# Differential attention layer followed by top-2 routed gated expert feed-forward network

A Trainium2 kernel in raw Bass, and a series of changes to it. Each change is traced through the code, then its result is given.

`attention_block` runs 8 batches of 48 unit steps each on five engine streams: SP moves data by DMA, Pool does the rotary work and the scatters, PE the matmuls, ACT the exponentials and PSUM copies, and DVE the maxima, mixing and scaling. The steps are software-pipelined, and the tail of a batch (`ctxT`, group norm, output projection, residual, layer norm, routing) runs inside the next batch's steps through the single PSUM tensor `tail`. Its rows live in one SBUF buffer, `x1`, which SP loads, DVE normalises, SP stores to `x1_dram` and Pool scatters by expert slot into `xs_dram`. `plan_block` turns the expert counts into tile tables, `expert_block` runs 72 tiles of 128 rows with two alternating buffers, and `combine_block` gathers two expert rows per token and normalises the sum. Counting semaphores order the streams, so most waits name a total over batches, tasks or tiles.

## The inputs

The reference program's inputs, by name, type and shape:

~~~text
L0_attn_x: float32 [8, 512, 512]
L0_attn_Wq: float32 [512, 1024]
L0_attn_Wk: float32 [512, 256]
L0_attn_Wv: float32 [512, 256]
L0_attn_Wo: float32 [1024, 512]
L0_attn_lambda_q1: float32 [32]
L0_attn_lambda_k1: float32 [32]
L0_attn_lambda_q2: float32 [32]
L0_attn_lambda_k2: float32 [32]
L0_attn_gn_w: float32 [1024]
L0_attn_gn_b: float32 [1024]
L0_ffn_gate_w: float32 [8, 512]
L0_ffn_w_gate: float32 [8, 512, 352]
L0_ffn_w_up: float32 [8, 512, 352]
L0_ffn_w_down: float32 [8, 352, 512]
~~~

## The kernel

This version passes the check below. Parts that the changes do not touch are left out, as marked.

~~~python
from contextlib import ExitStack
import math
import numpy as np
import concourse.bass as bass
from concourse import mybir
F32 = mybir.dt.float32
F32R = mybir.dt.float32r
BF16 = mybir.dt.bfloat16
I32 = mybir.dt.int32
U32 = mybir.dt.uint32
ALU = mybir.AluOpType
ACT = mybir.ActivationFunctionType
AX = mybir.AxisListType.X
P = 128
B, T, D = 8, 512, 512
H, KV, DH = 16, 4, 32
HD = 2 * DH
RK = H // KV
NT = T // P
DC = D // P
FC = H * HD // P
CQ = RK * HD + 2 * HD
NG = 2 * RK + 2
E, TOPK, I = 8, 2, 352
N = B * T
R = N + P
MT = (TOPK * N + E * (P - 1)) // P + 1
MT += MT % 2
EPS = 1e-5
LAMBDA_INIT = 0.8 - 0.6 * math.exp(-0.3 * 0)
NEG = -3.0e38
UNITS = [(0, (0, 1)), (0, (2, 3)), (1, (0, 1)), (1, (2, 3))] + [(i, (h,)) for i in (2, 3) for h in range(RK)]
NU = len(UNITS)
UB = NU * KV
assert UB % 6 == 0
PREP = {0: [("proj", 0)], 1: [("proj", 1)], 2: [("proj", 2)], 3: [("proj", 3)],
        4: [("stack", 0)], 5: [("stack", 1), ("stack", 2)], 6: [("stack", 3)], 7: [("stack", 4), ("stack", 5)],
        8: [("stack", 6)], 9: [("stack", 7)], 10: [("stack", 8)], 11: [("stack", 9)]}
PREP_ORDER = [x for s in range(NU) for x in PREP[s]]
PREP_N = len(PREP_ORDER)
PREP_LEAD = 2 * NT + NG
TAIL_PE = {c + 1: [("ctxT", c)] for c in range(FC)}
TAIL_PE[11] = [("gn", 0)]
OP0 = 20
for _i in range(NT):
    for _q in range(4):
        TAIL_PE[OP0 + 4 * _i + _q] = [("oproj", _i, _q)]
TAIL_PE[OP0 + 20] = [("xT", 0)]
# ... lines 49 to 53 left out
TAIL_ORDER = [("ctxT", c) for c in range(FC)] + [("gn", 0)] + [("oproj", i) for i in range(NT)] \
    + [("xT", i) for i in range(NT)] + [("logits", 0), ("rank", 0)]
TAIL_N = len(TAIL_ORDER)
def layer_kernel(nc, x, xT_d, wqkv_d, wo_d, lam_d, gnw_d, gnb_d, gate_d, wg_d, wu_d, wd_d,
                 rope_cos_d, rope_sin_d, ident_d, identb_d, maskb_d, tri_d, avg_d, small_d, plan_d, out):
    x1_dram = nc.dram_tensor("x1_rows", [N, D], F32, kind="Internal").ap()
    xs_dram = nc.dram_tensor("expert_in_rows", [E * R, D], F32, kind="Internal").ap()
    ys_dram = nc.dram_tensor("expert_out_rows", [MT * P, D], F32, kind="Internal").ap()
    with ExitStack() as keep:
        def sbk(name, shape, dt=F32):
            return keep.enter_context(nc.sbuf_tensor(name, shape, dt))
        ident = sbk("ident", [P, P])
        ones = sbk("ones", [P, P])
        slots = sbk("slots", [P, N // P, TOPK], U32)
        wts = sbk("wts", [P, N // P, TOPK])
        msum = sbk("msum", [P, E])
        exp_tab = sbk("exp_tab", [1, MT], I32)
        row_tab = sbk("row_tab", [1, MT], I32)
        out_slots = sbk("out_slots", [P, N // P, TOPK], U32)
        attention_block(nc, x, xT_d, wqkv_d, wo_d, lam_d, gnw_d, gnb_d, gate_d, rope_cos_d, rope_sin_d,
                        ident_d, identb_d, maskb_d, tri_d, avg_d, small_d, x1_dram, xs_dram,
                        ident, ones, slots, wts, msum)
        plan_block(nc, plan_d, xs_dram, ones, msum, slots, out_slots, exp_tab, row_tab)
        expert_block(nc, wg_d, wu_d, wd_d, xs_dram, ys_dram, ident, exp_tab, row_tab)
        combine_block(nc, x1_dram, ys_dram, out_slots, wts, out)
def attention_block(nc, x, xT_d, wqkv_d, wo_d, lam_d, gnw_d, gnb_d, gate_d, rope_cos_d, rope_sin_d,
                    ident_d, identb_d, maskb_d, tri_d, avg_d, small_d, x1_dram, xs_dram,
                    ident, ones, slots, wts, msum):
    with ExitStack() as ctx:
        def sb(name, shape, dt=F32):
            return ctx.enter_context(nc.sbuf_tensor(name, shape, dt))
        def pb(name, shape, dt=F32):
            return ctx.enter_context(nc.psum_tensor(name, shape, dt))
        def sem(name):
            return ctx.enter_context(nc.semaphore(name))
# ... lines 89 to 152 left out
        S = [pb(f"S{r}", [P, 1024]) for r in range(2)]
        PTp = pb("PTp", [P, 512])
        O = pb("O", [P, RK, HD])
# ... lines 156 to 197 left out
        NCONST = 14
        block = ctx.enter_context(nc.Block())
        waited = sem("waited")
        def apart(e):
            e.sem_inc(waited, 1)
        def at_least(e, s, v):
            if not isinstance(v, int) or v > 0:
                e.wait_ge(s, v)
        def prep_count(b, kv, kind, j, last=False):
            less = NT if last and kv == KV - 2 else 0
            return PREP_LEAD + PREP_N * (b * KV + kv) + PREP_ORDER.index((kind, j)) + 1 - less
        def tail_count(b, *task):
            return b * TAIL_N + TAIL_ORDER.index(task) + 1
        ACT_TAIL = [("ctxT", c) for c in range(FC)] + [("xT", i) for i in range(NT)]
        DVE_TAIL = [("gn", 0)] + [("oproj", i) for i in range(NT)] + [("logits", 0), ("rank", 0)]
        def tail_bank_free(e, b, *task):
# ... lines 214 to 217 left out
            if before in ACT_TAIL:
                e.wait_ge(tail_act, bb * len(ACT_TAIL) + ACT_TAIL.index(before) + 1)
            else:
                e.wait_ge(tail_dve, bb * len(DVE_TAIL) + DVE_TAIL.index(before) + 1)
        def batches(eng, body, end):
            body(0, True, False)
            with eng.Fori(1, B - 1) as b:
                body(b, False, False)
            body(B - 1, False, True)
            end(B)
        def steps(b, first, last):
            for s in range(UB):
                yield s, s // NU, b * UB + s
        def lagged(b, s, lag, first):
            if first and s < lag:
                return None
            return (s - lag) % UB, b * UB + s - lag
# ... lines 235 to 240 left out
        def _(sp):
            for dst, src in ((xT[:], xT_d[:, 0]), (wqkv[:], wqkv_d), (ident[:], ident_d), (rcos[:], rope_cos_d),
                             (rsin[:], rope_sin_d), (lam_in[:], lam_d.unsqueeze(0).broadcast_to([P, 4, DH])),
                             (identb[:], identb_d), (maskb[:], maskb_d), (avg[:], avg_d), (tri[:], tri_d),
                             (gnw[:], gnw_d), (gnb[:], gnb_d), (small[:], small_d), (gate[:], gate_d),
                             (wo[:], wo_d)):
                first_one = src.name == xT_d.name
                sp.dma_start(dst, src).then_inc(xT_in if first_one else consts_in, 16)
            def load_x(b):
                sp.dma_start(x1[:], x[b].rearrange("(i p) d -> p i d", p=P)).then_inc(x_in, 16)
            def store_x1(b):
                sp.wait_ge(x1_ready, NT * (b + 1))
                sp.dma_start(x1_dram[bass.ds(b * T, T), :].rearrange("(i p) d -> p i d", p=P), x1[:]) \
                  .then_inc(x1_stored, 16)
                sp.wait_ge(x1_stored, 16 * (b + 1))
                apart(sp)
                sp.wait_ge(scattered, 16 * NT * TOPK * (b + 1))
                apart(sp)
            def body(b, first, last):
                if not first:
                    load_x(b - 1)
                if not last:
                    sp.wait_ge(prep_full, prep_count(b, 1, "proj", NT - 1))
                    sp.dma_start(xT[:], xT_d[:, b + 1]).then_inc(xT_in, 16)
                if not first:
                    store_x1(b - 1)
            def end(b):
                load_x(b - 1)
                store_x1(b - 1)
            batches(nc.sync, body, end)
        @block.gpsimd
        def _(pool):
            ROPE_OPS = 8
            def rope(n, kv, first_ever=False):
                pool.wait_ge(prep_out, proj_out(n))
                if not (isinstance(n, int) and n == 0):
                    pool.wait_ge(hi_done, n)
                xe = qkv[:, :, 0:NG * DH].rearrange("p t (g j two) -> p t g j two", g=NG, two=2)
                oe = roped[:].rearrange("p t g (j two) -> p t g j two", two=2)
                x0, x1_ = xe[:, :, :, :, 0], xe[:, :, :, :, 1]
                base = n * ROPE_OPS
                if not (isinstance(n, int) and n < KV):
                    pool.wait_ge(ctx_full, (n - KV + 1) * NU)
                apart(pool)
                nc.gpsimd.tensor_copy(vals[kv][:], qkv[:, :, NG * DH:CQ]).then_inc(vals_ready, 1)
                nc.gpsimd.tensor_tensor(ra[:], x0, rcos[:], ALU.mult).then_inc(rope_step, 1)
                nc.gpsimd.tensor_tensor(rb[:], x1_, rsin[:], ALU.mult).then_inc(rope_step, 1)
                pool.wait_ge(rope_step, base + 2)
                nc.gpsimd.tensor_tensor(oe[:, :, :, :, 0], ra[:], rb[:], ALU.subtract).then_inc(rope_step, 1)
                pool.wait_ge(rope_step, base + 3)
                nc.gpsimd.tensor_tensor(ra[:], x0, rsin[:], ALU.mult).then_inc(rope_step, 1)
                nc.gpsimd.tensor_tensor(rb[:], x1_, rcos[:], ALU.mult).then_inc(rope_step, 1)
                pool.wait_ge(rope_step, base + 5)
                nc.gpsimd.tensor_tensor(oe[:, :, :, :, 1], ra[:], rb[:], ALU.add).then_inc(rope_done, 1)
                pool.wait_ge(hi_done, n + 1)
                r2 = roped[:].rearrange("p t g d -> p (t g) d")
                nc.gpsimd.tensor_tensor(split[:, :, 3 * DH:4 * DH], r2, split[:, :, 0:DH], ALU.subtract) \
                  .then_inc(rope_step, 1)
                pool.wait_ge(rope_step, base + 6)
                apart(pool)
                s4 = split[:].rearrange("p (t g) f -> p t g f", g=NG)
                nc.gpsimd.tensor_copy(s4[:, :, 0:2 * RK, 2 * DH:3 * DH], s4[:, :, 0:2 * RK, 3 * DH:4 * DH]) \
                  .then_inc(rope_step, 1)
                nc.gpsimd.tensor_copy(s4[:, :, 2 * RK:NG, DH:2 * DH], s4[:, :, 2 * RK:NG, 3 * DH:4 * DH]) \
                  .then_inc(rope_step, 1)
                pool.wait_ge(rope_step, base + 8)
                nc.gpsimd.nop().then_inc(split_done, 1)
            def proj_out(n):
# ... lines 309 to 311 left out
            def scatter(b):
                for i in range(NT):
                    for k in range(TOPK):
                        nc.gpsimd.indirect_dma_start(
                            xs_dram, bass.IndirectOffsetOnAxis(ap=idx[:, i, k:k + 1], axis=0), x1[:, i, :], None,
                        ).then_inc(scattered, 16)
            idx = sb("idx", [P, NT, TOPK], U32)
            idx_copied = sem("idx_copied")
            def body(b, first, last):
                for kv in range(KV):
                    if not (last and kv >= KV - 2):
                        rope(b * KV + kv + 2, (kv + 2) % KV)
                if not first:
                    send(b - 1)
            def send(b):
                pool.wait_ge(slots_ready, b + 1)
                apart(pool)
                nc.gpsimd.tensor_copy(idx[:], slots[:, bass.ds(b * NT, NT), :]).then_inc(idx_copied, 1)
                pool.wait_ge(idx_copied, b + 1)
                pool.wait_ge(x1_ready, NT * (b + 1))
                apart(pool)
                scatter(b)
            def end(b):
                send(b - 1)
                pool.wait_ge(scattered, 16 * b * NT * TOPK)
            pool.wait_ge(consts_in, 16 * NCONST)
            rope(0, 0)
            rope(1, 1)
            batches(nc.gpsimd, body, end)
        @block.tensor
        def _(pe):
            def proj(n_kv, t, count):
# ... lines 344 to 347 left out
                mm.then_inc(prep_full, 1)
            def stack(g, count):
                at_least(pe, prep_out, count - 1)
                for t in range(NT):
                    mm = nc.tensor.transpose(prep[:, t * P:(t + 1) * P], split[:, t * NG + g, :], ident[:])
                mm.then_inc(prep_full, 1)
# ... lines 354 to 365 left out
                        mm = nc.tensor.matmul(S[s % 2][:, o + i * P:o + (i + 1) * P], identb[:], maskb[:],
                                              start=False, stop=True)
                mm.then_inc(scores_ready, 1)
            def stack_out(n):
                if isinstance(n, int) and n == 0:
                    return PREP_LEAD
                less = NT if isinstance(n, int) and n == B * KV - 1 else 0
                return PREP_LEAD + PREP_N * (n - 1) + PREP_ORDER.index(("stack", NG - 1)) + 1 - less
            def transposes(sl, u):
                i, heads = UNITS[sl % NU]
                pe.wait_ge(mix_ready, u + 1)
                at_least(pe, pT_out, u)
                for a in range(len(heads)):
                    for j in range(i + 1):
                        o = (a * (i + 1) + j) * P
                        mm = nc.tensor.transpose(PTp[:, o:o + P], mixed[sl % 3][:, a * 256 + j * P:a * 256 + (j + 1) * P],
                                                 ident[:])
                mm.then_inc(pT_full, 1)
            def values(sl, u):
                i, heads = UNITS[sl % NU]
                kv = sl // NU
# ... lines 387 to 394 left out
                mm.then_inc(ctx_full, 1)
            def group_no(sl, u):
                local = (sl // NU) * NT + UNITS[sl % NU][0]
                if isinstance(u, int):
                    return (u // UB) * KV * NT + local
                return batch_of(u, sl) * (KV * NT) + local
            batch_reg = [0]
            def batch_of(u, sl):
                return batch_reg[0] if sl < UB - 3 else batch_reg[0] - 1
            def tail_task(b, task):
                kind = task[0]
                if kind == "ctxT":
                    c = task[1]
                    if c % (FC // KV) == 0:
                        pe.wait_ge(ctx_scaled, (b * KV + c // (FC // KV) + 1) * NT)
                    tail_bank_free(pe, b, *task)
                    for i in range(NT):
# ... lines 412 to 442 left out
                else:
# ... lines 444 to 451 left out
                    mm.then_inc(tail_full, 1)
            def body(b, first, last):
                batch_reg[0] = b
                for s, kv, u in steps(b, first, last):
                    scores(b, s, u, kv)
                    for kind, j in preps(s, kv, last):
                        count = prep_count(b, kv, kind, j, last)
                        if kind == "proj":
                            if j == 0 and kv == KV - 2:
                                pe.wait_ge(xT_in, 16 * (b + 2))
                            proj((kv + 2) % KV, j, count)
                        else:
                            if j == 0:
                                pe.wait_ge(split_done, b * KV + kv + 2)
                            stack(j, count)
                    if lagged(b, s, 2, first):
                        transposes(*lagged(b, s, 2, first))
                    if not first:
                        for task in TAIL_PE.get(s, []):
                            tail_task(b - 1, task)
                    if lagged(b, s, 3, first):
                        values(*lagged(b, s, 3, first))
            def end(b):
                batch_reg[0] = b
                for s in range(3):
                    if s < 2:
                        transposes(*lagged(b, s, 2, False))
                    values(*lagged(b, s, 3, False))
                for s in sorted(TAIL_PE):
                    for task in TAIL_PE[s]:
                        tail_task(b - 1, task)
# ... lines 483 to 492 left out
        @block.scalar
        def _(act):
            def take_proj(t, count, n):
                act.wait_ge(prep_full, count)
                if t == 0 and not (isinstance(n, int) and n == 0):
                    act.wait_ge(rope_done, n)
                nc.scalar.activation(qkv[:, t, :], prep[:, 0:CQ], ACT.Copy).then_inc(prep_out, 1)
            def take_stack(g, count, kvn):
                act.wait_ge(prep_full, count)
                dst = qT[kvn % 2][:, g, :] if g < 2 * RK else kT[kvn % 2][:, g - 2 * RK, :]
                nc.scalar.activation(dst, prep[:], ACT.Copy).then_inc(prep_out, 1)
# ... lines 504 to 545 left out
            def body(b, first, last):
                for s, kv, u in steps(b, first, last):
                    exps(s, u)
                    for kind, j in preps(s, kv, last):
                        count = prep_count(b, kv, kind, j, last)
                        if kind == "proj":
                            take_proj(j, count, b * KV + kv + 2)
                        else:
                            take_stack(j, count, kv + 1)
                    if lagged(b, s, 2, first):
                        take_probsT(*lagged(b, s, 2, first))
                    if not first:
                        for task in mine.get(s, []):
                            tail_task(b - 1, task)
            def end(b):
                for s in range(2):
                    take_probsT(*lagged(b, s, 2, False))
                for s in sorted(mine):
                    for task in mine[s]:
                        tail_task(b - 1, task)
# ... lines 566 to 574 left out
        def _(dve):
# ... lines 576 to 615 left out
            def scale_out(b, sl, u):
# ... lines 617 to 621 left out
                if i == 0 and not (isinstance(b, int) and b == 0):
                    dve.wait_ge(tail_full, tail_count(b - 1, "ctxT", (kv + 1) * (FC // KV) - 1))
                nc.vector.tensor_tensor(ctxn[:, i, kv * RK * HD:(kv + 1) * RK * HD].rearrange("p (h d) -> p h d", h=RK),
                                        O[:], rsum[kv % 2][:, i, 0, :].unsqueeze(2).broadcast_to([P, RK, HD]),
                                        ALU.mult).then_inc(ctx_scaled, 1)
            links = [0]
            LINKS = 21
            def link(b, ins):
                links[0] += 1
                ins.then_inc(t_step, 1)
                dve.wait_ge(t_step, b * LINKS + links[0])
            def tail_work(b, what, j):
# ... lines 634 to 639 left out
                elif what == "gstats":
# ... lines 641 to 644 left out
                    link(b, nc.vector.tensor_tensor(st2[:, :, 1], st[:, :, 0], st[:, :, 0], ALU.mult))
                    nc.vector.tensor_tensor(st2[:, :, 1], st2[:, :, 1], st[:, :, 1], ALU.add).then_inc(st_ready, 1)
                elif what == "gvar":
                    dve.wait_ge(tail_full, tail_count(b, "gn", 0))
                    ins = nc.vector.tensor_copy(gst[:].rearrange("p c s -> p (c s)"), tail[:, 0:2 * FC])
                    ins.then_inc(tail_dve, 1)
                    dve.wait_ge(tail_dve, b * len(DVE_TAIL) + 1)
                    link(b, nc.vector.tensor_tensor(gvar[:], gst[:, :, 0], gst[:, :, 0], ALU.mult))
# ... lines 653 to 661 left out
                elif what == "norm":
                    ins = nc.vector.tensor_scalar(ctxT[:, j, :], ctxT[:, j, :], gsc[:, j:j + 1], gbi[:, j:j + 1],
                                                  ALU.mult, ALU.add)
                    if j == FC - 1:
                        ins.then_inc(norm_ready, 1)
                elif what == "resid":
                    if j == 0:
                        dve.wait_ge(x_in, 16 * (b + 1))
                    dve.wait_ge(tail_full, tail_count(b, "oproj", j))
                    nc.vector.tensor_tensor(x1[:, j, :], tail[:], x1[:, j, :], ALU.add).then_inc(tail_dve, 1)
                    dve.wait_ge(tail_dve, b * len(DVE_TAIL) + DVE_TAIL.index(("oproj", j)) + 1)
                    link(b, nc.vector.bn_stats(out=bx[:, j, :], in_=x1[:, j, :]))
                    apart(dve)
                    ins = nc.vector.bn_aggr(mv[:, j, :], bx[:, j, :])
                    if j == NT - 1:
                        ins.then_inc(mv_ready, 1)
                elif what == "ln":
                    if j == 0:
                        dve.wait_ge(xsd_ready, b + 1)
                        link(b, nc.vector.reciprocal(xrs[:], xsd[:]))
                    nc.vector.tensor_scalar(x1[:, j, :], x1[:, j, :], mv[:, j, 0:1], xrs[:, j:j + 1],
                                            ALU.subtract, ALU.mult).then_inc(x1_ready, 1)
                elif what == "route":
                    dve.wait_ge(tail_full, tail_count(b, "logits", 0))
                    nc.vector.tensor_copy(lg[:].rearrange("p i e -> p (i e)"), tail[:, 0:NT * E]).then_inc(tail_dve, 1)
                    dve.wait_ge(tail_dve, b * len(DVE_TAIL) + DVE_TAIL.index(("logits", 0)) + 1)
                    apart(dve)
                    for i in range(NT):
# ... lines 690 to 700 left out
                    link(b, ins)
                    nc.vector.tensor_tensor(member[:], pick[:, 0], pick[:, 1], ALU.add).then_inc(member_ready, 1)
                elif what == "slots":
                    dve.wait_ge(tail_full, tail_count(b, "rank", 0))
                    nc.vector.tensor_tensor(rank[:].rearrange("p i e -> p (i e)"), tail[:, 0:NT * E],
                                            small[:, 1].rearrange("p i e -> p (i e)"), ALU.add).then_inc(tail_dve, 1)
                    dve.wait_ge(tail_dve, b * len(DVE_TAIL) + DVE_TAIL.index(("rank", 0)) + 1)
                    for k in range(TOPK):
                        nc.vector.tensor_tensor(pr[:, k], rank[:], pick[:, k], ALU.mult)
# ... lines 710 to 712 left out
                    link(b, nc.vector.tensor_reduce(slotf[:].rearrange("p k i -> p (k i)"),
                                                    pr[:].rearrange("p k i e -> p (k i) e"), AX, ALU.add))
                    nc.vector.tensor_copy(slots[:, here, :], slotf[:].rearrange("p k i -> p i k")).then_inc(slots_ready, 1)
                    dve.wait_ge(ed_ready, b + 1)
                    link(b, nc.vector.tensor_scalar(ed1[:], ed[:], 1.0, None, ALU.add))
                    link(b, nc.vector.reciprocal(wts[:, here, 0], ed1[:]))
                    nc.vector.tensor_tensor(wts[:, here, 1], ed[:], wts[:, here, 0], ALU.mult)
            mine = {c + 2: [("bn", c)] for c in range(FC)}
            mine[9] = mine.get(9, []) + [("gstats", 0)]
            mine[12] = [("gvar", 0)]
            mine[14] = [("gaffine", 0), ("norm", 0)]
            for c in range(1, FC):
                mine.setdefault(14 + c // 2 + c % 2, []).append(("norm", c))
            for i in range(NT):
                mine.setdefault(OP0 + 4 * i + 4, []).append(("resid", i))
            for i in range(NT):
                mine.setdefault(OP0 + 18 + i // 2, []).append(("ln", i))
            mine[OP0 + 25] = [("route", 0)]
            mine[OP0 + 27] = [("slots", 0)]
            def body(b, first, last):
                links[0] = 0
                for s, kv, u in steps(b, first, last):
                    if lagged(b, s, 4, first):
                        sl, ul = lagged(b, s, 4, first)
                        scale_out(b if s >= 4 else b - 1, sl, ul)
                    maxes(s, u)
                    if lagged(b, s, 1, first):
                        mix(*lagged(b, s, 1, first))
                    if s % NU == HI_STEP and not (last and kv >= KV - 2):
                        high_parts(b * KV + kv + 2 - HI_LAG)
                    if s % NU == HI_STEP and last and kv >= KV - 2 and kv - (KV - 2) < HI_LAG:
                        high_parts(b * KV + kv + 2 - HI_LAG)
                    if not first:
                        for what, j in mine.get(s, []):
                            tail_work(b - 1, what, j)
            def end(b):
                links[0] = 0
                mix(*lagged(b, 0, 1, False))
                for s in range(4):
                    sl, ul = lagged(b, s, 4, False)
                    scale_out(b - 1, sl, ul)
                for s in sorted(mine):
                    for what, j in mine[s]:
                        tail_work(b - 1, what, j)
                assert links[0] == LINKS, links[0]
# ... lines 758 to 761 left out
            lv = lam_in[:].rearrange("p (c two) d -> p c two d", two=2)
            nc.vector.tensor_tensor(lam_pr[:], lv[:, :, 0], lv[:, :, 1], ALU.mult).then_inc(lam_step, 1)
            dve.wait_ge(lam_step, 2)
            nc.vector.tensor_reduce(lam_s[:], lam_pr[:], AX, ALU.add).then_inc(lam_step, 1)
            dve.wait_ge(lam_exp, 1)
            nc.vector.scalar_tensor_tensor(out=neg_lam[:], in0=lam_e[:, 1:2], scalar=-LAMBDA_INIT, in1=lam_e[:, 0:1],
                                           op0=ALU.add, op1=ALU.subtract).then_inc(lam_ready, 1)
            dve.wait_ge(lam_ready, 1)
            high_parts(0)
            if HI_LAG == 0:
                high_parts(1)
            batches(nc.vector, body, end)
HI_STEP = 1
HI_LAG = 1
def plan_block(nc, plan_d, xs_dram, ones, msum, slots, out_slots, exp_tab, row_tab):
    with ExitStack() as ctx:
        def sb(name, shape, dt=F32):
            return ctx.enter_context(nc.sbuf_tensor(name, shape, dt))
        def sem(name):
            return ctx.enter_context(nc.semaphore(name))
        plan = sb("plan", [P, 2 * E + E * E + 2 * MT * E])
        zrow = sb("zrow", [P, D])
        cnt = sb("cnt", [P, E])
        padf = sb("padf", [P, E])
        padi = sb("padi", [P, E], U32)
        ni = sb("ni", [P, E], I32)
        ni2 = sb("ni2", [P, E], I32)
        nt = sb("nt", [P, E])
        gap = sb("gap", [P, E])
        sf = sb("sf", [P, N // P * TOPK])
        so = sb("so", [P, N // P * TOPK])
        hop = sb("hop", [P, E - 1, N // P * TOPK])
        cp = sb("cp", [1, E, E])
        ci = sb("ci", [1, E])
        ge = sb("ge", [1, MT, E])
        gn = sb("gn", [1, MT, E])
        ek = sb("ek", [1, MT])
        sk = sb("sk", [1, MT])
# ... lines 800 to 802 left out
        cps = ctx.enter_context(nc.psum_tensor("cps", [P, E], F32))
# ... lines 804 to 812 left out
        @block.sync
        def _(sp):
            sp.dma_start(plan[:], plan_d).then_inc(plan_in, 16)
        @block.tensor
        def _(pe):
            nc.tensor.matmul(cps[:], ones[:], msum[:], start=True, stop=True).then_inc(cnt_full, 1)
        @block.gpsimd
        def _(pool):
            pool.wait_ge(pad_ready, 1)
            for e in range(E):
                nc.gpsimd.indirect_dma_start(xs_dram, bass.IndirectOffsetOnAxis(ap=padi[:, e:e + 1], axis=0),
                                             zrow[:], None).then_inc(padded, 16)
            pool.wait_ge(padded, 16 * E)
        @block.vector
        def _(dve):
            links = [0]
            def link(ins):
                links[0] += 1
                ins.then_inc(chain, 1)
                dve.wait_ge(chain, links[0])
            nc.vector.memset(zrow[:], 0.0)
            dve.wait_ge(plan_in, 16)
            dve.wait_ge(cnt_full, 1)
            link(nc.vector.tensor_copy(cnt[:], cps[:]))
            link(nc.vector.tensor_tensor(padf[:], cnt[:], region, ALU.add))
            nc.vector.tensor_copy(padi[:], padf[:]).then_inc(pad_ready, 1)
            link(nc.vector.tensor_scalar(nt[:], cnt[:], float(P - 1), None, ALU.add))
            link(nc.vector.tensor_copy(ni[:], nt[:]))
            link(nc.vector.tensor_scalar(ni2[:], ni[:], P.bit_length() - 1, None, ALU.arith_shift_right))
            link(nc.vector.tensor_copy(nt[:], ni2[:]))
            nc.vector.tensor_copy(sf[:], slots[:].rearrange("p t k -> p (t k)"))
            link(nc.vector.tensor_scalar(gap[:], nt[:], float(P), -float(R), ALU.mult, ALU.add))
            for e in range(1, E):
                ins = nc.vector.tensor_scalar(hop[:, e - 1, :], sf[:], float(e * R), gap[:, e - 1:e], ALU.is_ge, ALU.mult)
            link(ins)
            link(nc.vector.tensor_reduce(so[:], hop[:].rearrange("p e s -> p s e"), AX, ALU.add))
            link(nc.vector.tensor_tensor(so[:], so[:], sf[:], ALU.add))
            nc.vector.tensor_copy(out_slots[:].rearrange("p t k -> p (t k)"), so[:])
            link(nc.vector.tensor_tensor(cp[:], incl, nt[0:1, :].unsqueeze(1).broadcast_to([1, E, E]), ALU.mult))
            link(nc.vector.tensor_reduce(ci[:], cp[:], AX, ALU.add))
            link(nc.vector.tensor_tensor(ge[:], kio, ci[:].unsqueeze(1).broadcast_to([1, MT, E]), ALU.is_ge))
            link(nc.vector.tensor_tensor(gn[:], ge[:], nt[0:1, :].unsqueeze(1).broadcast_to([1, MT, E]), ALU.mult))
            nc.vector.tensor_reduce(ek[:], ge[:], AX, ALU.add)
            link(nc.vector.tensor_reduce(sk[:], gn[:], AX, ALU.add))
            link(nc.vector.tensor_scalar(live[:], ge[:, :, E - 1], -1.0, 1.0, ALU.mult, ALU.add))
            link(nc.vector.tensor_tensor(jk[:], kio[:, :, 0], sk[:], ALU.subtract))
            link(nc.vector.tensor_tensor(jk[:], jk[:], live[:], ALU.mult))
            link(nc.vector.tensor_tensor(ek[:], ek[:], live[:], ALU.mult))
            link(nc.vector.tensor_scalar(rk[:], ek[:], float(R), None, ALU.mult))
            link(nc.vector.scalar_tensor_tensor(out=rk[:], in0=jk[:], scalar=float(P), in1=rk[:],
                                                op0=ALU.mult, op1=ALU.add))
            nc.vector.tensor_copy(exp_tab[:], ek[:])
            link(nc.vector.tensor_copy(row_tab[:], rk[:]))
def expert_block(nc, wg_d, wu_d, wd_d, xs_dram, ys_dram, ident, exp_tab, row_tab):
    IC = [(0, P), (P, P), (2 * P, I - 2 * P)]
    with ExitStack() as ctx:
        def sb(name, shape, dt=F32):
            return ctx.enter_context(nc.sbuf_tensor(name, shape, dt))
        def pb(name, shape):
            return ctx.enter_context(nc.psum_tensor(name, shape, F32))
        def sem(name):
            return ctx.enter_context(nc.semaphore(name))
        GU = 2 * I
# ... lines 876 to 886 left out
        G = [pb(f"G{r}", [P, 512]) for r in range(2)]
        U = [pb(f"U{r}", [P, 512]) for r in range(2)]
        hTp = pb("hTp", [P, 512])
        Y = [pb(f"Y{r}", [P, 512]) for r in range(2)]
# ... lines 891 to 904 left out
        NW = 4 * E
        def load_weights(eng, experts):
            for e in experts:
                eng.dma_start(wgu_v[:, e, :, 0, :], wg_d[e].rearrange("(c p) i -> p c i", p=P)).then_inc(w_in, 16)
                eng.dma_start(wgu_v[:, e, :, 1, :], wu_d[e].rearrange("(c p) i -> p c i", p=P)).then_inc(w_in, 16)
                eng.dma_start(wd_v[:, e, 0:2, :], wd_d[e, 0:2 * P].rearrange("(c p) d -> p c d", p=P)).then_inc(w_in, 16)
                eng.dma_start(wd_v[0:I - 2 * P, e, 2, :], wd_d[e, 2 * P:I]).then_inc(w_in, 16)
        @block.sync
        def _(sp):
            def load(k, r, wait):
                row = nc.sync.value_load(row_tab[0:1, bass.ds(k, 1)], min_val=0, max_val=(E - 1) * R + N)
                if wait:
                    sp.wait_ge(xT_full, k - 1)
                sp.dma_start(xin[r][:], xs_dram[bass.ds(row, P), :]).then_inc(rows_in[r], 16)
            load(0, 0, False)
            load(1, 1, False)
            load_weights(sp, range(0, E, 2))
            with nc.sync.Fori(1, MT // 2) as m:
                for r in range(2):
                    load(m * 2 + r, r, True)
        @block.scalar
        def _(act):
            load_weights(act, range(1, E, 2))
            def take_xT(k, r):
                act.wait_ge(xT_full, k + 1)
                if not (isinstance(k, int) and k < 2):
                    act.wait_ge(gu_full, k - 1)
                nc.scalar.activation(xinT[r][:], xTp[:], ACT.Copy).then_inc(xT_out, 1)
            def silu(k, r):
                act.wait_ge(g_full, k + 1)
                if not (isinstance(k, int) and k < 2):
                    act.wait_ge(hid_ready, k - 1)
                nc.scalar.activation(sg[r][:], G[r][:, 0:I], ACT.Silu).then_inc(silu_done, 1)
            def store(k, r):
                act.wait_ge(y_out, k + 1)
                act.dma_start(ys_dram[bass.ds(k * P, P), :], yo[r][:]).then_inc(y_stored[r], 16)
            take_xT(0, 0)
            take_xT(1, 1)
            silu(0, 0)
            def pair(m):
                for r in range(2):
                    k = m * 2 + r
                    take_xT(k + 2, r)
                    silu(k + 1, 1 - r)
                    store(k, r)
            pair(0)
            with nc.scalar.Fori(1, MT // 2 - 1) as m:
                pair(m)
            silu(MT - 1, 1)
            store(MT - 2, 0)
            store(MT - 1, 1)
            for r in range(2):
                act.wait_ge(y_stored[r], 16 * MT // 2)
        @block.tensor
        def _(pe):
            def expert(k):
                return nc.tensor.value_load(exp_tab[0:1, bass.ds(k, 1)], min_val=0, max_val=E - 1)
# ... lines 962 to 968 left out
            def fills(k, r):
                return 16 * (k // 2 + 1) if isinstance(k, int) else (k - r) * 8 + 16
# ... lines 971 to 1022 left out
        def _(dve):
            def hidden(k, r):
                dve.wait_ge(silu_done, k + 1)
                dve.wait_ge(gu_full, k + 1)
                if not (isinstance(k, int) and k < 2):
                    dve.wait_ge(hT_full, k - 1)
                nc.vector.tensor_tensor(hid[r][:], U[r][:, 0:I], sg[r][:], ALU.mult).then_inc(hid_ready, 1)
            def take_hT(k, r):
                dve.wait_ge(hT_full, k + 1)
                if not (isinstance(k, int) and k < 2):
                    dve.wait_ge(y_full, k - 1)
                nc.vector.tensor_copy(hidT[r][:, 0:2 * P], hTp[:, 0:2 * P])
                w = I - 2 * P
                nc.vector.tensor_copy(hidT[r][0:w, 2 * P:3 * P], hTp[0:w, 2 * P:3 * P]).then_inc(hT_out, 1)
            def take_y(k, r):
                dve.wait_ge(y_full, k + 1)
                if not (isinstance(k, int) and k < 2):
                    dve.wait_ge(y_stored[r], 16 * (k // 2) if isinstance(k, int) else (k - r) * 8)
                nc.vector.tensor_copy(yo[r][:], Y[r][:]).then_inc(y_out, 1)
            hidden(0, 0)
            take_hT(0, 0)
            def pair(m):
                for r in range(2):
                    k = m * 2 + r
                    hidden(k + 1, 1 - r)
                    take_y(k, r)
                    take_hT(k + 1, 1 - r)
            pair(0)
            with nc.vector.Fori(1, MT // 2 - 1) as m:
                pair(m)
            hidden(MT - 1, 1)
            take_y(MT - 2, 0)
            take_hT(MT - 1, 1)
            take_y(MT - 1, 1)
def combine_block(nc, x1_dram, ys_dram, slots, wts, out):
    NTT = N // P
    with ExitStack() as ctx:
        def sb(name, shape, dt=F32):
            return ctx.enter_context(nc.sbuf_tensor(name, shape, dt))
        def sem(name):
            return ctx.enter_context(nc.semaphore(name))
        G = 4
# ... lines 1065 to 1084 left out
        def apart(e):
            e.sem_inc(waited, 1)
# ... lines 1087 to 1090 left out
        def _(sp):
            with nc.sync.Fori(0, rounds) as m:
                for r in range(G):
                    t = m * G + r
                    sp.wait_ge(idx_ready, t + 1)
                    sp.dma_start(xr[r][:], x1_dram[bass.ds(t * P, P), :]).then_inc(x_in[r], 16)
        @block.gpsimd
        def _(pool):
            def gather(t, r, wait):
                if wait:
                    pool.wait_ge(summed, t - G + 1)
                    apart(pool)
                nc.gpsimd.tensor_copy(idx[r][:], slots[:, bass.ds(t, 1), :].rearrange("p a k -> p (a k)")) \
                  .then_inc(idx_ready, 1)
                pool.wait_ge(idx_ready, t + 1)
                apart(pool)
                for k in range(TOPK):
                    nc.gpsimd.indirect_dma_start(ya[r][:, k, :], None, ys_dram,
                                                 bass.IndirectOffsetOnAxis(ap=idx[r][:, k:k + 1], axis=0)) \
                      .then_inc(gathered[r], 16)
            for r in range(G):
                gather(r, r, False)
            with nc.gpsimd.Fori(1, rounds) as m:
                for r in range(G):
                    gather(m * G + r, r, True)
        @block.scalar
        def _(act):
            def root(t, r):
                act.wait_ge(mv_ready, t + 1)
                nc.scalar.activation(sd[r][:], mv[r][:, 1:2], ACT.Sqrt, bias=eps_t[:, 0:1]).then_inc(sd_ready, 1)
            def store(t, r):
                act.wait_ge(done, t + 1)
                act.dma_start(out_f[bass.ds(t * P, P), :], res[r][:]).then_inc(stored[r], 16)
            act.wait_ge(eps_set, 1)
            with nc.scalar.Fori(0, rounds) as m:
                for r in range(G):
                    root(m * G + r, r)
                    store(m * G + r, r)
            for r in range(G):
                act.wait_ge(stored[r], 16 * rounds)
        @block.vector
        def _(dve):
            CH = 4
            nc.vector.memset(eps_t[:], EPS).then_inc(eps_set, 1)
            def tile(m, r, wait):
                t = m * G + r
                base = t * CH
                w = wts[:, bass.ds(t, 1), :].rearrange("p a k -> p (a k)")
                dve.wait_ge(gathered[r], 32 * (m + 1))
                dve.wait_ge(x_in[r], 16 * (m + 1))
                if wait:
                    dve.wait_ge(stored[r], 16 * m)
                nc.vector.scalar_tensor_tensor(out=res[r][:], in0=ya[r][:, 0, :], scalar=w[:, 0:1], in1=xr[r][:],
                                               op0=ALU.mult, op1=ALU.add).then_inc(chain, 1)
                dve.wait_ge(chain, base + 1)
                nc.vector.scalar_tensor_tensor(out=res[r][:], in0=ya[r][:, 1, :], scalar=w[:, 1:2], in1=res[r][:],
                                               op0=ALU.mult, op1=ALU.add).then_inc(summed, 1)
                dve.wait_ge(summed, t + 1)
                nc.vector.bn_stats(out=bs[r][:], in_=res[r][:]).then_inc(chain, 1)
                dve.wait_ge(chain, base + 2)
                apart(dve)
                nc.vector.bn_aggr(mv[r][:], bs[r][:]).then_inc(mv_ready, 1)
                dve.wait_ge(sd_ready, t + 1)
                nc.vector.reciprocal(rs[r][:], sd[r][:]).then_inc(chain, 1)
                dve.wait_ge(chain, base + 3)
                nc.vector.tensor_scalar(res[r][:], res[r][:], mv[r][:, 0:1], rs[r][:, 0:1],
                                        ALU.subtract, ALU.mult).then_inc(done, 1)
                dve.wait_ge(done, t + 1)
                nc.vector.nop().then_inc(chain, 1)
            for r in range(G):
                tile(0, r, False)
            with nc.vector.Fori(1, rounds) as m:
                for r in range(G):
                    tile(m, r, True)
def kernel(L0_attn_x, L0_attn_Wq, L0_attn_Wk, L0_attn_Wv, L0_attn_Wo, L0_attn_lambda_q1, L0_attn_lambda_k1,
# ... lines 1166 to 1170 left out
    def c(a):
        return np.ascontiguousarray(np.asarray(a))
# ... lines 1173 to 1211 left out
    args = [nc.dram_tensor(f"in_{n}", arrays[n].shape, mybir.dt.from_np(arrays[n].dtype), kind="ExternalInput").ap()
            for n in names]
    o = nc.dram_tensor("out_y", (B, T, D), F32, kind="ExternalOutput").ap()
# ... lines 1215 to 1218 left out
~~~

## The check

Each version is built for the chip and then run in the instruction-level simulator with its race detector on. The run must end, and the outputs must be finite and agree with the reference within bounds. A version can fail by a data race (a PSUM bank conflict among them), a semaphore race, a deadlock, NaN or inf, wrong values, a read of memory that it has not written, or a refusal by the build. The simulator fills memory that was never written with NaN and refuses most reads of bytes that still belong to an earlier tile.

## Change 1, to the kernel above

This one passes the check and is taken as given; some later changes start from it.

~~~diff
--- before.py
+++ after.py
@@ -247,15 +247,13 @@
                 first_one = src.name == xT_d.name
                 sp.dma_start(dst, src).then_inc(xT_in if first_one else consts_in, 16)
             def load_x(b):
+                at_least(sp, x1_stored, 16 * b)
+                at_least(sp, scattered, 16 * b * NT * TOPK)
                 sp.dma_start(x1[:], x[b].rearrange("(i p) d -> p i d", p=P)).then_inc(x_in, 16)
             def store_x1(b):
                 sp.wait_ge(x1_ready, NT * (b + 1))
                 sp.dma_start(x1_dram[bass.ds(b * T, T), :].rearrange("(i p) d -> p i d", p=P), x1[:]) \
                   .then_inc(x1_stored, 16)
-                sp.wait_ge(x1_stored, 16 * (b + 1))
-                apart(sp)
-                sp.wait_ge(scattered, 16 * NT * TOPK * (b + 1))
-                apart(sp)
             def body(b, first, last):
                 if not first:
                     load_x(b - 1)
~~~

## Change 2, on top of change 1

~~~diff
--- before.py
+++ after.py
@@ -247,8 +247,6 @@
                 first_one = src.name == xT_d.name
                 sp.dma_start(dst, src).then_inc(xT_in if first_one else consts_in, 16)
             def load_x(b):
-                at_least(sp, x1_stored, 16 * b)
-                at_least(sp, scattered, 16 * b * NT * TOPK)
                 sp.dma_start(x1[:], x[b].rearrange("(i p) d -> p i d", p=P)).then_inc(x_in, 16)
             def store_x1(b):
                 sp.wait_ge(x1_ready, NT * (b + 1))
~~~

The change removes the waits on `x1_stored` and `scattered` from `load_x`, so that the load of a batch into `x1` is issued with no wait of its own. Two things are to be checked: whether the previous batch's store and scatters have finished reading `x1` before it is overwritten, and whether the last store into `x1_dram` has landed before `combine_block` reads it.

After `ln`, three parties read `x1`: the store DMA, the router's `("xT", i)` tasks on PE and the scatters on Pool. The only wait in `store_x1` is `sp.wait_ge(x1_ready, NT * (b + 1))`. DVE raises that count in `OP0 + 18 + i // 2`, steps 38 and 39, while the first `xT` stands at `OP0 + 20`, step 40, and the scatters wait for `slots_ready` from step 47.

So at `x1_ready` 4 SP issues batch 0's store, enters its next body and issues `load_x(1)` with nothing in front of it. That write into `x1` is unordered against PE's transposes of batch 0, which can then route rows of batch 1. The scatters are unheld as well, but they start steps after the PE reads, so the clash with PE is met first. `idx` loses its order too; its rewrite for batch 1 needs this very load.

The last store is closed: `plan_in` from 16 engines behind it, then `pad_ready` and `idx_ready`, precede the reads of `x1_dram`. The race on `x1` stands.

Verdict: it fails with a data race.

Result: the version failed with a data race.

~~~text
RaceCondition: Single-core race (core 0)
WRITE(x1) without proper synchronization with prior op READ(x1) which is PE instruction #1604, but this WRITE is only synchronized with PE instructions through #1583. The current op is SDMA packets on HWDGE queue of SP (qSPDynamicHW) engines 0,1,2,3,4,5,6,7,8,9,10,11,12,13,14,15 (#19 on engine 0).
Prior Instruction I-3016 :  PE Matmult wait:S[tail_dve]>=R[PE_tmp_3013] out=[dt.float32@tail_set:[[512, 128], [1, 128]]] in=[dt.float32@ident_set:[[128, 128], [1, 128]], dt.float32@x1_set:[[2048, 128], [1, 128]]] start_tensor_calc=True stop_tensor_calc=True is_transpose=True tile_size=(128, 128) tile_position=(0, 0) 
[cut]
~~~

## Change 3, on top of change 1

This one passes the check and is taken as given; some later changes start from it.

~~~diff
--- before.py
+++ after.py
@@ -265,6 +265,7 @@
             def end(b):
                 load_x(b - 1)
                 store_x1(b - 1)
+                sp.wait_ge(x1_stored, 16 * b)
             batches(nc.sync, body, end)
         @block.gpsimd
         def _(pool):
@@ -323,6 +324,7 @@
                     send(b - 1)
             def send(b):
                 pool.wait_ge(slots_ready, b + 1)
+                at_least(pool, scattered, 16 * b * NT * TOPK)
                 apart(pool)
                 nc.gpsimd.tensor_copy(idx[:], slots[:, bass.ds(b * NT, NT), :]).then_inc(idx_copied, 1)
                 pool.wait_ge(idx_copied, b + 1)
@@ -715,7 +717,7 @@
                     link(b, nc.vector.tensor_scalar(ed1[:], ed[:], 1.0, None, ALU.add))
                     link(b, nc.vector.reciprocal(wts[:, here, 0], ed1[:]))
                     nc.vector.tensor_tensor(wts[:, here, 1], ed[:], wts[:, here, 0], ALU.mult)
-            mine = {c + 2: [("bn", c)] for c in range(FC)}
+            mine = {c + 1: [("bn", c)] for c in range(FC)}
             mine[9] = mine.get(9, []) + [("gstats", 0)]
             mine[12] = [("gvar", 0)]
             mine[14] = [("gaffine", 0), ("norm", 0)]
~~~

## Change 4, on top of change 3

~~~diff
--- before.py
+++ after.py
@@ -39,7 +39,7 @@
 PREP_ORDER = [x for s in range(NU) for x in PREP[s]]
 PREP_N = len(PREP_ORDER)
 PREP_LEAD = 2 * NT + NG
-TAIL_PE = {c + 1: [("ctxT", c)] for c in range(FC)}
+TAIL_PE = {c: [("ctxT", c)] for c in range(FC)}
 TAIL_PE[11] = [("gn", 0)]
 OP0 = 20
 for _i in range(NT):
@@ -58,7 +58,7 @@
                  rope_cos_d, rope_sin_d, ident_d, identb_d, maskb_d, tri_d, avg_d, small_d, plan_d, out):
     x1_dram = nc.dram_tensor("x1_rows", [N, D], F32, kind="Internal").ap()
     xs_dram = nc.dram_tensor("expert_in_rows", [E * R, D], F32, kind="Internal").ap()
-    ys_dram = nc.dram_tensor("expert_out_rows", [MT * P, D], F32, kind="Internal").ap()
+    ys_dram = nc.dram_tensor("expert_out_rows", [E * R, D], F32, kind="Internal").ap()
     with ExitStack() as keep:
         def sbk(name, shape, dt=F32):
             return keep.enter_context(nc.sbuf_tensor(name, shape, dt))
@@ -69,13 +69,12 @@
         msum = sbk("msum", [P, E])
         exp_tab = sbk("exp_tab", [1, MT], I32)
         row_tab = sbk("row_tab", [1, MT], I32)
-        out_slots = sbk("out_slots", [P, N // P, TOPK], U32)
         attention_block(nc, x, xT_d, wqkv_d, wo_d, lam_d, gnw_d, gnb_d, gate_d, rope_cos_d, rope_sin_d,
                         ident_d, identb_d, maskb_d, tri_d, avg_d, small_d, x1_dram, xs_dram,
                         ident, ones, slots, wts, msum)
-        plan_block(nc, plan_d, xs_dram, ones, msum, slots, out_slots, exp_tab, row_tab)
+        plan_block(nc, plan_d, xs_dram, ones, msum, exp_tab, row_tab)
         expert_block(nc, wg_d, wu_d, wd_d, xs_dram, ys_dram, ident, exp_tab, row_tab)
-        combine_block(nc, x1_dram, ys_dram, out_slots, wts, out)
+        combine_block(nc, x1_dram, ys_dram, slots, wts, out)
 def attention_block(nc, x, xT_d, wqkv_d, wo_d, lam_d, gnw_d, gnb_d, gate_d, rope_cos_d, rope_sin_d,
                     ident_d, identb_d, maskb_d, tri_d, avg_d, small_d, x1_dram, xs_dram,
                     ident, ones, slots, wts, msum):
@@ -369,8 +368,7 @@
             def stack_out(n):
                 if isinstance(n, int) and n == 0:
                     return PREP_LEAD
-                less = NT if isinstance(n, int) and n == B * KV - 1 else 0
-                return PREP_LEAD + PREP_N * (n - 1) + PREP_ORDER.index(("stack", NG - 1)) + 1 - less
+                return PREP_LEAD + PREP_N * (n - 1) + PREP_ORDER.index(("stack", NG - 1)) + 1
             def transposes(sl, u):
                 i, heads = UNITS[sl % NU]
                 pe.wait_ge(mix_ready, u + 1)
@@ -400,7 +398,7 @@
                 return batch_of(u, sl) * (KV * NT) + local
             batch_reg = [0]
             def batch_of(u, sl):
-                return batch_reg[0] if sl < UB - 3 else batch_reg[0] - 1
+                return batch_reg[0] if sl < UB - 4 else batch_reg[0] - 1
             def tail_task(b, task):
                 kind = task[0]
                 if kind == "ctxT":
@@ -773,7 +771,7 @@
             batches(nc.vector, body, end)
 HI_STEP = 1
 HI_LAG = 1
-def plan_block(nc, plan_d, xs_dram, ones, msum, slots, out_slots, exp_tab, row_tab):
+def plan_block(nc, plan_d, xs_dram, ones, msum, exp_tab, row_tab):
     with ExitStack() as ctx:
         def sb(name, shape, dt=F32):
             return ctx.enter_context(nc.sbuf_tensor(name, shape, dt))
@@ -784,13 +782,9 @@
         cnt = sb("cnt", [P, E])
         padf = sb("padf", [P, E])
         padi = sb("padi", [P, E], U32)
-        ni = sb("ni", [P, E], I32)
-        ni2 = sb("ni2", [P, E], I32)
-        nt = sb("nt", [P, E])
-        gap = sb("gap", [P, E])
-        sf = sb("sf", [P, N // P * TOPK])
-        so = sb("so", [P, N // P * TOPK])
-        hop = sb("hop", [P, E - 1, N // P * TOPK])
+        ni = sb("ni", [1, E], I32)
+        ni2 = sb("ni2", [1, E], I32)
+        nt = sb("nt", [1, E])
         cp = sb("cp", [1, E, E])
         ci = sb("ci", [1, E])
         ge = sb("ge", [1, MT, E])
@@ -836,22 +830,14 @@
             link(nc.vector.tensor_copy(cnt[:], cps[:]))
             link(nc.vector.tensor_tensor(padf[:], cnt[:], region, ALU.add))
             nc.vector.tensor_copy(padi[:], padf[:]).then_inc(pad_ready, 1)
-            link(nc.vector.tensor_scalar(nt[:], cnt[:], float(P - 1), None, ALU.add))
+            link(nc.vector.tensor_scalar(nt[:], cnt[0:1, :], float(P - 1), None, ALU.add))
             link(nc.vector.tensor_copy(ni[:], nt[:]))
             link(nc.vector.tensor_scalar(ni2[:], ni[:], P.bit_length() - 1, None, ALU.arith_shift_right))
             link(nc.vector.tensor_copy(nt[:], ni2[:]))
-            nc.vector.tensor_copy(sf[:], slots[:].rearrange("p t k -> p (t k)"))
-            link(nc.vector.tensor_scalar(gap[:], nt[:], float(P), -float(R), ALU.mult, ALU.add))
-            for e in range(1, E):
-                ins = nc.vector.tensor_scalar(hop[:, e - 1, :], sf[:], float(e * R), gap[:, e - 1:e], ALU.is_ge, ALU.mult)
-            link(ins)
-            link(nc.vector.tensor_reduce(so[:], hop[:].rearrange("p e s -> p s e"), AX, ALU.add))
-            link(nc.vector.tensor_tensor(so[:], so[:], sf[:], ALU.add))
-            nc.vector.tensor_copy(out_slots[:].rearrange("p t k -> p (t k)"), so[:])
-            link(nc.vector.tensor_tensor(cp[:], incl, nt[0:1, :].unsqueeze(1).broadcast_to([1, E, E]), ALU.mult))
+            link(nc.vector.tensor_tensor(cp[:], incl, nt[:].unsqueeze(1).broadcast_to([1, E, E]), ALU.mult))
             link(nc.vector.tensor_reduce(ci[:], cp[:], AX, ALU.add))
             link(nc.vector.tensor_tensor(ge[:], kio, ci[:].unsqueeze(1).broadcast_to([1, MT, E]), ALU.is_ge))
-            link(nc.vector.tensor_tensor(gn[:], ge[:], nt[0:1, :].unsqueeze(1).broadcast_to([1, MT, E]), ALU.mult))
+            link(nc.vector.tensor_tensor(gn[:], ge[:], nt[:].unsqueeze(1).broadcast_to([1, MT, E]), ALU.mult))
             nc.vector.tensor_reduce(ek[:], ge[:], AX, ALU.add)
             link(nc.vector.tensor_reduce(sk[:], gn[:], AX, ALU.add))
             link(nc.vector.tensor_scalar(live[:], ge[:, :, E - 1], -1.0, 1.0, ALU.mult, ALU.add))
@@ -936,8 +922,9 @@
                     act.wait_ge(hid_ready, k - 1)
                 nc.scalar.activation(sg[r][:], G[r][:, 0:I], ACT.Silu).then_inc(silu_done, 1)
             def store(k, r):
+                row = nc.scalar.value_load(row_tab[0:1, bass.ds(k, 1)], min_val=0, max_val=(E - 1) * R + N)
                 act.wait_ge(y_out, k + 1)
-                act.dma_start(ys_dram[bass.ds(k * P, P), :], yo[r][:]).then_inc(y_stored[r], 16)
+                act.dma_start(ys_dram[bass.ds(row, P), :], yo[r][:]).then_inc(y_stored[r], 16)
             take_xT(0, 0)
             take_xT(1, 1)
             silu(0, 0)
~~~

The change stores expert output at `row_tab` rows of a larger `ys_dram`, gathers by `slots`, moves `ctxT` tasks one step earlier, and edits `stack_out` and `batch_of`. Two things are to be checked: whether `stack_out` and `batch_of` yield counts that are both reachable and late enough, and whether `ys_dram` stores fill the rows `slots` names without two unordered stores to one row.

`values` runs three steps behind, so in body b only units 45 to 47 belong to batch b - 1; `sl < UB - 4` puts unit 44 there too. Unit 44 opens group i = 3 of kv 3, local number 15. In the loop `group_no` then gives 16(b - 1) + 15 instead of 16b + 15, and as a total of `ctx_scaled`, which `scale_out` raises once per group, that was passed a batch ago. Nothing keeps PE's step 47 from writing `O` while DVE's `scale_out` of unit 43, also step 47, reads group i = 2; of DVE's work PE's `transposes` there await only a mix of step 46. `O` is 1 KiB, one bank, and the Trainium skill's page "PSUM — Partial Sum Buffer" makes that a collision.

`stack_out(31)` is a second fault, 452 against a last `prep_count` of 448, but it belongs to the final batch, after the loop.

At `ys_dram`, tiles past the filled ones have `live` 0, so all store rows 0 to 127, and neighbours in different `yo` slots have no wait between them. That third fault lies in `expert_block`, later still.

Verdict: it fails with a data race.

Result: the version failed with a data race.

~~~text
PsumBankConflict: PSUM bank conflict (core 0): DVE READ(O) and the earlier PE WRITE(O) both use PSUM bank 5, partitions 0-31, and nothing orders them: the earlier instruction is PE instruction #1763 and engine DVE is only synchronized with PE instructions through #1747. Two engines may not access one 2048-byte PSUM bank within the same 32-partition quadrant at the same time, reads included and whether or not their bytes overlap (here partitions 0-127 on PE and 0-127 on DVE): the bank is one single-ported RAM per partition and the hardware does not arbitrate. On trn2 the NEFF runs to completion and NRT reports TRAINIUM_NC_ERROR_TYPE_PSUM_COLLISION (NRT_EXEC_COMPLETED_WITH_ERR, code 1004), a colliding read can return corrupted data and a colliding Activation or DVE write is mostly dropped; measured for every pairing of a PE write, an Activation read or write and a DVE read or write in one block, clean across quadrants and across banks. Order the two with a semaphore wait, or put them on different banks. (neuron-cc's scheduler fences such pairs, in a pass concourse does not run; Tile serializes the accesses to each PSUM bank.)
[cut]
~~~

## Change 5, on top of change 3

~~~diff
--- before.py
+++ after.py
@@ -39,7 +39,7 @@
 PREP_ORDER = [x for s in range(NU) for x in PREP[s]]
 PREP_N = len(PREP_ORDER)
 PREP_LEAD = 2 * NT + NG
-TAIL_PE = {c + 1: [("ctxT", c)] for c in range(FC)}
+TAIL_PE = {c: [("ctxT", c)] for c in range(FC)}
 TAIL_PE[11] = [("gn", 0)]
 OP0 = 20
 for _i in range(NT):
@@ -247,8 +247,6 @@
                 first_one = src.name == xT_d.name
                 sp.dma_start(dst, src).then_inc(xT_in if first_one else consts_in, 16)
             def load_x(b):
-                at_least(sp, x1_stored, 16 * b)
-                at_least(sp, scattered, 16 * b * NT * TOPK)
                 sp.dma_start(x1[:], x[b].rearrange("(i p) d -> p i d", p=P)).then_inc(x_in, 16)
             def store_x1(b):
                 sp.wait_ge(x1_ready, NT * (b + 1))
~~~

The change runs each `ctxT` task one step earlier on the tensor engine and removes the waits on `x1_stored` and `scattered` from `load_x`. Two things are to be checked: whether the `ctx_scaled` and `tail_bank_free` waits of the moved tasks can be met at their new steps, and whether the previous batch's store and scatters have finished reading `x1` before `load_x` overwrites it.

Chunk 6 moves to PE's step 6 and needs unit 47 of the finished batch, which `scale_out` takes in DVE step 3. PE's `transposes` in step 6 already await unit 4's mix from DVE step 5, so `ctx_scaled` is there. For the bank, `bn` c sits in DVE step c + 1, so ACT copies chunk c no later than its own step c + 1, from `scores`, preps and `transposes` that PE issues ahead of that step's tail tasks. Both waits can be met.

`x1` of batch 0 is read by the store, by PE's `xT` tasks from `OP0 + 20`, step 40, and by the scatters after `slots_ready`, step 47. `load_x` has lost both waits, and the `scattered` wait in `send` holds Pool, not SP. SP passes `sp.wait_ge(x1_ready, NT * (b + 1))` on DVE's `ln` of steps 38 and 39, issues the store, and opens its next body with `load_x(1)`. That DMA writes `x1` with no order against PE's transposes of batch 0, nor against the later scatters. The PE reads come first, and the race is on `x1`.

Verdict: it fails with a data race.

Result: the version failed with a data race.

~~~text
RaceCondition: Single-core race (core 0)
WRITE(x1) without proper synchronization with prior op READ(x1) which is PE instruction #1604, but this WRITE is only synchronized with PE instructions through #1583. The current op is SDMA packets on HWDGE queue of SP (qSPDynamicHW) engines 0,1,2,3,4,5,6,7,8,9,10,11,12,13,14,15 (#19 on engine 0).
Prior Instruction I-3026 :  PE Matmult wait:S[tail_dve]>=R[PE_tmp_3023] out=[dt.float32@tail_set:[[512, 128], [1, 128]]] in=[dt.float32@ident_set:[[128, 128], [1, 128]], dt.float32@x1_set:[[2048, 128], [1, 128]]] start_tensor_calc=True stop_tensor_calc=True is_transpose=True tile_size=(128, 128) tile_position=(0, 0) 
[cut]
~~~

## Change 6, on top of change 1

~~~diff
--- before.py
+++ after.py
@@ -247,8 +247,6 @@
                 first_one = src.name == xT_d.name
                 sp.dma_start(dst, src).then_inc(xT_in if first_one else consts_in, 16)
             def load_x(b):
-                at_least(sp, x1_stored, 16 * b)
-                at_least(sp, scattered, 16 * b * NT * TOPK)
                 sp.dma_start(x1[:], x[b].rearrange("(i p) d -> p i d", p=P)).then_inc(x_in, 16)
             def store_x1(b):
                 sp.wait_ge(x1_ready, NT * (b + 1))
@@ -265,6 +263,7 @@
             def end(b):
                 load_x(b - 1)
                 store_x1(b - 1)
+                sp.wait_ge(x1_stored, 16 * b)
             batches(nc.sync, body, end)
         @block.gpsimd
         def _(pool):
~~~

The change removes the waits on `x1_stored` and `scattered` from `load_x` and adds one wait on `x1_stored` after the last `store_x1`. Two things are to be checked: whether the previous batch's store and scatters have finished reading `x1` before the next load writes it, and whether the scatters have finished reading `idx` before `send` rewrites it.

SP's stream around `x1` is now `load_x(b - 1)`, the `xT` load, `store_x1(b - 1)`, then `load_x(b)` of the next body. Its one wait there on work over `x1` is `x1_ready`, raised by DVE's `ln` in steps 38 and 39. PE's `("xT", 0)` stands at `OP0 + 20`, step 40, and reads the normalised rows after that; the scatters follow `slots_ready` from step 47. With `x1_ready` at 4 SP issues the store and at once `load_x(1)`, so the write into `x1` is unordered against PE's transposes of batch 0 and against the scatters. The wait added in `end` comes after all eight loads and holds none of them.

`send(b)` rewrites `idx` after `slots_ready` alone. The removed wait used to order it: `scattered`, then the load, `x_in`, `resid` and at last `slots_ready`. Now batch 0's scatters have no order before the second rewrite, a second fault. It is met later, because batch 1's slots need `x_in` at 32, which the racing load of `x1` itself supplies.

Verdict: it fails with a data race.

Result: the version failed with a data race.

~~~text
RaceCondition: Single-core race (core 0)
WRITE(x1) without proper synchronization with prior op READ(x1) which is PE instruction #1604, but this WRITE is only synchronized with PE instructions through #1583. The current op is SDMA packets on HWDGE queue of SP (qSPDynamicHW) engines 0,1,2,3,4,5,6,7,8,9,10,11,12,13,14,15 (#19 on engine 0).
Prior Instruction I-3017 :  PE Matmult wait:S[tail_dve]>=R[PE_tmp_3014] out=[dt.float32@tail_set:[[512, 128], [1, 128]]] in=[dt.float32@ident_set:[[128, 128], [1, 128]], dt.float32@x1_set:[[2048, 128], [1, 128]]] start_tensor_calc=True stop_tensor_calc=True is_transpose=True tile_size=(128, 128) tile_position=(0, 0) 
[cut]
~~~

## Change 7, on top of change 3

~~~diff
--- before.py
+++ after.py
@@ -39,7 +39,7 @@
 PREP_ORDER = [x for s in range(NU) for x in PREP[s]]
 PREP_N = len(PREP_ORDER)
 PREP_LEAD = 2 * NT + NG
-TAIL_PE = {c + 1: [("ctxT", c)] for c in range(FC)}
+TAIL_PE = {c: [("ctxT", c)] for c in range(FC)}
 TAIL_PE[11] = [("gn", 0)]
 OP0 = 20
 for _i in range(NT):
@@ -254,6 +254,10 @@
                 sp.wait_ge(x1_ready, NT * (b + 1))
                 sp.dma_start(x1_dram[bass.ds(b * T, T), :].rearrange("(i p) d -> p i d", p=P), x1[:]) \
                   .then_inc(x1_stored, 16)
+                sp.wait_ge(x1_stored, 16 * (b + 1))
+                apart(sp)
+                sp.wait_ge(scattered, 16 * NT * TOPK * (b + 1))
+                apart(sp)
             def body(b, first, last):
                 if not first:
                     load_x(b - 1)
~~~

The change runs each `ctxT` task one step earlier on the tensor engine and makes `store_x1` wait on `x1_stored` and `scattered` after its DMA, beside the waits in `load_x`. Two things are to be checked: whether the `scattered` wait in `store_x1` can be met without a DMA that the sync engine issues later, and whether the moved tasks' `ctx_scaled` and `tail_bank_free` waits can be met.

In SP's body b, `store_x1(b - 1)` now awaits `scattered` at 128b. Pool issues those scatters in `send(b - 1)` at the end of its own body b, after ropes up to n = 4b + 5, `slots_ready` and `x1_ready`. The last two ropes use batch b + 1, for which PE awaits `xT_in` at `16 * (b + 2)`: the first load plus the b + 1 loads of bodies 0 to b. The slots need `resid`, and so `load_x(b - 1)`. SP issues both DMAs ahead of `store_x1(b - 1)` in the same body, so the wait needs no later DMA. The waits in `load_x` then ask for counts already reached.

Chunk 6, now in PE step 6, needs unit 47, scaled in DVE step 3; PE's `transposes` there already await a mix of DVE step 5. Chunks 0, 2 and 4 need units scaled a body earlier. For the bank, `bn` c sits in DVE step c + 1, so ACT copies chunk c no later than its step c + 1, from work PE issues ahead of that step's tail task. The moved waits are met.

Verdict: it passes the check.

Result: the version passed the check.
